# A change to a kernel

A Trainium2 kernel in raw Bass for eight cores. Each change is traced through the code before it is run; then its result is given, and at the end why.

## The inputs

From the reference program:

~~~python
kernel_name = 'mk_seq_preln_d2_jaxref_1024_3ebe4b'
~~~

The reference program's inputs, by name, type and shape, before any split over the cores:

~~~text
L0_attn_x: float32 [8, 2048, 1024]
L0_attn_norm_scale: float32 [1024]
L0_attn_w_in: float32 [1024, 4256]
L0_attn_conv_weight: float32 [4, 2048]
L0_attn_conv_bias: float32 [2048]
L0_attn_A_log: float32 [32]
L0_attn_dt_bias: float32 [32]
L0_attn_w_out: float32 [2048, 1024]
L0_ffn_W1: float32 [4096, 1024]
L0_ffn_b1: float32 [4096]
L0_ffn_W2: float32 [1024, 4096]
L0_ffn_b2: float32 [1024]
L1_attn_Wq: float32 [1024, 1024]
L1_attn_Wk: float32 [1024, 1024]
L1_attn_Wv: float32 [1024, 1024]
L1_attn_Wg: float32 [1024, 1024]
L1_attn_bg: float32 [1024]
L1_attn_Wo: float32 [1024, 1024]
L1_ffn_w_gate: int32 [3072, 1024]
L1_ffn_w_up: int32 [3072, 1024]
L1_ffn_w_down: int32 [1024, 3072]
~~~

## The kernel

This version passes the check below. Parts that the changes do not touch are left out, as marked.

~~~python
from contextlib import ExitStack
import numpy as np
import concourse.bass as bass
import concourse.mybir as mybir
from concourse.bass_utils import run_bass_kernel_spmd
from concourse.alu_op_type import AluOpType as ALU
F32 = mybir.dt.float32
BF16 = mybir.dt.bfloat16
I32 = mybir.dt.int32
AF = mybir.ActivationFunctionType
AX = mybir.AxisListType
D = 1024
T = 2048
DI = 2048
NH = 32
KC = 8
TILE = 512
# ... lines 18 to 30 left out
def phase_A(nc, main, G):
    ntiles = T // TILE
    NQ = 4
    NG = 6
    NS = 8
    NU = 50
    P = Scope(nc, main, "pA_")
    xr, sid, sidb = G["xr"], G["sid"], G["sidb"]
    def ext(name, shape):
        return nc.dram_tensor(name, shape, F32, kind="ExternalInput").ap()
    W = ext("A_W", [NU, 128, 1024])
    convT = ext("A_convT", [128, 64])
    cbT = ext("A_cbT", [128, 16])
    nscT = ext("A_nscT", [128, 8])
    alog = ext("A_alog", [NH, 1])
    dtbias = ext("A_dtbias", [NH, 1])
    late = ext("A_late", [128, TILE])
# ... lines 48 to 54 stand in the diff
    rstd = P.sb("rstd", [128, TILE], F32)
    rms = P.sb("rms", [128, TILE], F32)
    ptmp = [P.sb(f"ptmp{i}", [128, TILE], F32) for i in range(2)]
    sbm = [P.sb(f"sbm{i}", [128, TILE + 4], BF16) for i in range(4)]
    halo = P.sb("halo", [128, 64], BF16)
# ... lines 60 to 62 left out
    Xd = [P.sb(f"Xd{i}", [128, 16 * 192], BF16) for i in range(2)]
    X2 = P.sb("X2", [128, DI], BF16)
    eb = [P.sb(f"eb{i}", [128, TILE], F32) for i in range(2)]
    CE = [P.sb(f"CE{i}", [128, TILE], BF16) for i in range(4)]
    Rh = P.sb("Rh", [72, NH * 128], BF16)
# ... lines 68 to 70 left out
    ring = [P.sb(f"ring{i}", [128, 1024], BF16) for i in range(NS)]
    R0 = P.sb("R0", [NH, TILE], F32)
    R1 = P.sb("R1", [NH, TILE], F32)
    R2 = P.sb("R2", [NH, TILE], F32)
    R3 = P.sb("R3", [NH, TILE], F32)
# ... lines 76 to 78 left out
    msb = P.sb("msb", [128, 320], F32)
    BT = P.sb("BT", [128, 256], BF16)
    eLd = P.sb("eLd", [NH, 64], F32)
    slate = P.sb("slate", [128, TILE], BF16)
    spick = P.sb("spick", [NH, 16], F32)
    shalf = P.sb("shalf", [NH, 128], F32)
    ones32 = P.sb("ones32", [NH, 128], F32)
    zero32 = P.sb("zero32", [NH, 1], F32)
    scw = P.sb("scw", [128, 64], F32)
    scb = P.sb("scb", [128, 16], F32)
    snsc = P.sb("snsc", [128, 8], F32)
    salog = P.sb("salog", [NH, 1], F32)
    sdtb = P.sb("sdtb", [NH, 1], F32)
    negA = P.sb("negA", [NH, 1], F32)
    epsr = P.sb("epsr", [128, 1], F32)
    U = Scope(nc, main, "pAu_")
# ... lines 95 to 97 left out
    U = Scope(nc, main, "pAv_")
    xq = [U.sb(f"xq{i}", [128, TILE], BF16) for i in range(4)]
    t1 = [U.sb(f"t1_{i}", [128, TILE], F32) for i in range(2)]
    U.close()
    eps = G["eps"]
    onesD = G["onesD"]
    U = Scope(nc, main, "pAp_")
    bank = [U.ps(f"bank{i}", [128, 512], F32) for i in range(8)]
    U.close()
    U = Scope(nc, main, "pAq_")
    bankb = [U.ps(f"bankb{i}", [128, 1024], BF16) for i in range(8)]
# ... lines 109 to 116 stand in the diff
    CASTS = (0, 2, 6, 10, 18, 34)
    def nth_E(m):
# ... lines 119 to 124 stand in the diff
            return S["p_pj"], 18 * i + u + 1
        if u < 34:
            return S["p_gt"], 16 * i + u - 17
        return S["p_o" if u % 2 else "p_w"], 8 * i + (u - 34) // 2 + 1
    def bcast(ap, shape, axis):
        return ap.unsqueeze(axis).broadcast_to(shape)
    def sp(e):
        xv = xr[:].rearrange("p (c t) -> p c t", c=KC)
        xi = G["x_in"].rearrange("(c p) t -> p c t", p=128)
        e.dma_start(xv[:, 0:4, 0:TILE], xi[:, 0:4, 0:TILE]).then_inc(S["d_x0"], 16)
        e.dma_start(xv[:, 4:8, 0:TILE], xi[:, 4:8, 0:TILE]).then_inc(S["d_x0b"], 16)
        for i in range(ntiles):
            for u in range(NU):
                n = NU * i + u
                if i == 0 and u in CASTS:
                    e.wait_ge(S["d_c%d" % CASTS.index(u)], 16)
                if u == 18:
                    e.wait_ge(S["v_dt"], 10 * i + 8)
# ... lines 143 to 146 left out
                    for l in range(2):
                        for q in range(NQ):
                            e.dma_start(Rh[64 + 2 * q + l:65 + 2 * q + l, :].rearrange("l (h t) -> l h t", h=NH),
                                        Lst[32 * l:32 * l + 32, q * 128:(q + 1) * 128]).then_inc(S["d_L"], 16)
                if u == 24 and i + 1 < ntiles:
                    e.dma_start(xv[:, :, (i + 1) * TILE:(i + 2) * TILE],
                                xi[:, :, (i + 1) * TILE:(i + 2) * TILE]).then_inc(S["d_x%d" % (i + 1)], 16)
                if n >= NS:
                    e.wait_ge(*unit_used(n - NS))
                e.dma_start(ring[n % NS][:], wt[u]).then_inc(S["d_w%d" % (n % NS)], 16)
    def norm_sums(e, i, j):
        n = 16 * i + j
        if n >= 4:
            e.wait_ge(S["p_st"], n - 3)
        e.activation(xq[n % 4][:], x_tile(i, j // 2), AF.Square if j % 2 else AF.Copy).then_inc(S["a_xq"], 1)
    def norm_scales(e, i):
        b = 6 * i
        e.wait_ge(S["p_st"], 16 * i + 15)
        if i > 0:
            e.wait_ge(S["g_res"], 24 * i)
            e.wait_ge(S["v_xn"], 16 * i)
        e.activation(mean[:], stat[0][:, 0:TILE], AF.Copy).then_inc(S["a_ln"], 1)
        e.wait_ge(S["a_ln"], b + 1)
        e.activation(rms[:], mean[:], AF.Square).then_inc(S["a_ln"], 1)
        e.wait_ge(S["v_ln"], 4 * i + 1)
        e.activation(rstd[:], var[:], AF.Ln, bias=eps[:, 0:1]).then_inc(S["a_ln"], 1)
        e.wait_ge(S["a_ln"], b + 3)
        e.activation(rstd[:], rstd[:], AF.Exp, scale=-0.5).then_inc(S["a_ln"], 1)
# ... lines 175 to 184 left out
    def gate_silu(e, i, j):
        n = 16 * i + j
        r = 21 + j if j < NG else j - NG
        e.wait_ge(S["p_gt"], n + 1)
        if n >= NG:
            e.wait_ge(S["v_yg"], n - NG + 1)
        e.activation(sg[n % NG][:], bank[r % 6][:, 0:TILE], AF.Silu).then_inc(S["a_gt"], 1)
# ... lines 192 to 213 left out
    def act(e):
# ... lines 215 to 230 left out
        for i in range(ntiles):
# ... lines 232 to 240 left out
            e.activation(R1[:], R1[:], AF.Exp, scale=-1.0).then_inc(S["a_dt"], 1)
            e.wait_ge(S["a_dt"], 7 * i + 3)
            e.activation(R1[:], R1[:], AF.Ln, bias=1.0).then_inc(S["a_dt"], 1)
            e.wait_ge(S["p_pj"], 18 * i + 2)
            if i > 0:
                e.wait_ge(S["g_CE"], 16 * i)
            e.activation(C2[:], bank[1][:, 0:TILE], AF.Copy).then_inc(S["a_pj"], 1)
            for c in range(16):
                n = 16 * i + c
                src = bank[(2 + c) % 6]
                e.wait_ge(S["p_pj"], 18 * i + 3 + c)
                if n >= 4:
                    e.wait_ge(S["v_cv"], 5 * (n - 3))
                e.activation(sbm[n % 4][:, 3:3 + TILE], src[:, 0:TILE], AF.Copy).then_inc(S["a_cx"], 1)
                if n >= 2:
                    e.wait_ge(S["a_cv"], n - 1)
                e.activation(cvt[n % 2][:], src[:, 0:TILE], AF.Identity, scale=scw[:, 4 * c + 3:4 * c + 4],
                             bias=scb[:, c:c + 1]).then_inc(S["a_pj"], 1)
                if c == 1:
                    e.wait_ge(S["v_dt"], 10 * i + 7)
                    if i > 0:
                        e.wait_ge(S["p_E"], 48 * i)
                        e.wait_ge(S["d_L"], 128 * i)
                    e.activation(Lst[0:32, :], R2[:], AF.Copy, scale=-1.0).then_inc(S["a_dt"], 1)
                    e.activation(R1[:], R2[:], AF.Exp).then_inc(S["a_dt"], 1)
                if c == 2:
                    e.wait_ge(S["v_dt"], 10 * i + 9)
                    e.activation(R3[:], R3[:], AF.Exp).then_inc(S["a_dt"], 1)
# ... lines 269 to 271 left out
            e.wait_ge(S["p_ms"], 2 * i + 1)
            if i > 0:
                e.wait_ge(S["p_sU"], 4 * i)
            e.activation(BT[:], bankb[2][:, 0:256], AF.Copy).then_inc(S["a_bt"], 1)
            for j in range(NG):
                gate_silu(e, i, j)
            for p in range(4):
                exp_L(e, i, p)
            for m in range(32):
# ... lines 281 to 284 left out
                if m >= 2 and m % 2 == 0 and m // 2 + 3 < 16:
                    exp_L(e, i, m // 2 + 3)
                if m >= 3 and m % 2 == 1:
                    y_out(e, i, (m - 3) // 2)
                if m % 8 == 5 and 4 * i + m // 8 < 4 * ntiles - 1:
# ... lines 290 to 301 stand in the diff
        b = 4 * i
        e.wait_ge(S["p_st"], 16 * i + 16)
        e.wait_ge(S["a_ln"], 6 * i + 2)
        e.tensor_tensor(var[:], stat[1][:, 0:TILE], rms[:], ALU.subtract).then_inc(S["v_ln"], 1)
        e.wait_ge(S["a_ln"], 6 * i + 4)
        e.tensor_tensor(rms[:], rstd[:], rstd[:], ALU.mult).then_inc(S["v_ln"], 1)
        e.wait_ge(S["v_ln"], b + 2)
        e.tensor_tensor(var[:], rms[:], var[:], ALU.mult).then_inc(S["v_ln"], 1)
        e.wait_ge(S["a_ln"], 6 * i + 6)
# ... lines 311 to 324 stand in the diff
        e.wait_ge(S["a_dt"], 7 * i + 2)
        e.tensor_scalar(R0[:], R0[:], sdtb[:, 0:1], 0.0, ALU.add, ALU.max).then_inc(S["v_dt"], 1)
        e.wait_ge(S["a_dt"], 7 * i + 4)
        e.wait_ge(S["v_dt"], b + 1)
        e.tensor_tensor(R0[:], R0[:], R1[:], ALU.add).then_inc(S["v_dt"], 1)
        e.wait_ge(S["v_dt"], b + 2)
        e.tensor_scalar(R1[:], R0[:], negA[:, 0:1], None, ALU.mult, ALU.bypass).then_inc(S["v_dt"], 1)
        e.wait_ge(S["v_dt"], b + 3)
        for q in range(NQ):
            e.tensor_tensor_scan(R2[:, q * 128:(q + 1) * 128], ones32[:], R1[:, q * 128:(q + 1) * 128],
                                 zero32[:, 0:1], ALU.mult, ALU.add).then_inc(S["v_dt"], 1)
    def dt_second(e, i):
        e.wait_ge(S["a_dt"], 7 * i + 5)
        e.wait_ge(S["v_dt"], 10 * i + 7)
        e.scalar_tensor_tensor(Lst[32:64, :], R2[:], -1.0, Lst[0:32, :], ALU.mult,
                               ALU.subtract).then_inc(S["v_dt"], 1)
        L4 = R2[:].rearrange("p (q t) -> p q t", q=NQ)
        e.tensor_tensor(R3[:].rearrange("p (q t) -> p q t", q=NQ), L4[:, :, 127:128].broadcast_to([NH, NQ, 128]),
                        L4, ALU.subtract).then_inc(S["v_dt"], 1)
        e.wait_ge(S["a_dt"], 7 * i + 6)
        e4 = R1[:].rearrange("p (q t) -> p q t", q=NQ)
        e.tensor_tensor(eLd[:].rearrange("p (q j) -> p q j", q=NQ), bcast(spick[:], [NH, NQ, 16], 1),
                        e4[:, :, 127:128].broadcast_to([NH, NQ, 16]), ALU.mult).then_inc(S["v_dt"], 1)
    def conv(e, i, c):
# ... lines 349 to 352 left out
        e.tensor_copy(src[:, 0:3], hal).then_inc(S["v_cv"], 1)
        e.wait_ge(S["a_cx"], n + 1)
        e.wait_ge(S["a_pj"], 18 * i + 3 + c)
        for k in range(3):
            e.wait_ge(S["v_cv"], b + 1 + k)
# ... lines 358 to 383 stand in the diff
        e.memset(epsr[:], 1e-6)
        e.memset(halo[:], 0.0)
        e.memset(state[:], 0.0)
        e.memset(Xd[0][:], 0.0)
# ... lines 388 to 396 stand in the diff
        for i in range(ntiles):
            dt_first(e, i)
            for c in range(16):
                conv(e, i, c)
                if c == 0:
                    dt_second(e, i)
            e.wait_ge(S["p_ms"], 2 * i + 1)
            if i > 0:
                e.wait_ge(S["g_dec"], 4 * i)
            e.tensor_copy(msb[:], bank[0][:, 0:320]).then_inc(S["v_ms"], 1)
# ... lines 407 to 413 stand in the diff
                e.wait_ge(S["a_E"], 48 * i + nth_E(m) + 1)
                if 32 * i + m >= 4:
                    e.wait_ge(S["p_y"], 32 * i + m - 3)
                e.tensor_tensor(Mb[m % 4][:].rearrange("p (h t) -> p h t", h=4),
                                Ef[m % 3][:].rearrange("p (h t) -> p h t", h=4),
                                bcast(Gm[:, q * 128:(q + 1) * 128], [128, 4, 128], 1),
                                ALU.mult).then_inc(S["v_M"], 1)
                if g == 2:
                    e.wait_ge(S["p_sU"], n + 1)
                    e.wait_ge(S["g_dec"], n + 1)
# ... lines 424 to 431 stand in the diff
                hj = hb[:, j * TILE:(j + 1) * TILE]
# ... lines 433 to 459 stand in the diff
                tmp = ptmp[c % 2]
                if c == 0:
                    e.wait_ge(S["a_ln"], 6 * i + 4)
                e.tensor_tensor(tmp[:], x_tile(i, c), mean[:], ALU.subtract).then_inc(S["g_res"], 1)
                e.wait_ge(S["g_res"], b + 1)
                e.tensor_tensor(tmp[:], tmp[:], rstd[:], ALU.mult).then_inc(S["g_res"], 1)
# ... lines 466 to 472 stand in the diff
                q = pc // 4
                n = 4 * i + q
                if pc % 4 == 2:
                    e.wait_ge(S["v_ms"], 2 * i + 1)
                    if n >= 1:
                        e.wait_ge(S["v_st"], 2 * n)
                        e.wait_ge(S["a_sb"], 2 * n)
# ... lines 480 to 490 stand in the diff
                e.tensor_tensor(CE[m % 4][:].rearrange("p (j t) -> p j t", j=4),
                                eb[m % 2][:].rearrange("p (j t) -> p j t", j=4),
                                bcast(C2[:, q * 128:(q + 1) * 128], [128, 4, 128], 1),
                                ALU.mult).then_inc(S["g_CE"], 1)
    def norm_pe(e, i, j):
        e.wait_ge(S["a_xq"], 16 * i + j + 1)
        e.matmul(stat[j % 2][:, 0:TILE], onesD[:], xq[(16 * i + j) % 4][:], start=(j < 2),
                 stop=(j >= 14)).then_inc(S["p_st"], 1)
    def project(e, i, u, dst):
        n = NU * i + u
        e.wait_ge(S["d_w%d" % (n % NS)], 16 * (n // NS + 1))
        for k in range(KC):
            op = e.matmul(dst[:, 0:TILE], ring[n % NS][:, k * 128:(k + 1) * 128], xn[:, k * TILE:(k + 1) * TILE],
# ... lines 504 to 508 left out
    def exponents(e, i, m):
# ... lines 510 to 512 left out
        e.matmul(bank[s % 2][:, 0:TILE], Lst[:, q * 128:(q + 1) * 128], Rh[:, g * 512:(g + 1) * 512],
                 start=True, stop=False)
        e.matmul(bank[s % 2][:, 0:TILE], sidb[:], slate[:], start=False, stop=True).then_inc(S["p_E"], 1)
    def rows_L(e, i, p):
# ... lines 517 to 519 left out
        for k in range(4):
            j = 4 * b + k
            op = e.matmul(bank[s % 2][:, k * 128:(k + 1) * 128], Rh[0:64, j * 256 + 64:j * 256 + 192],
                          Lst[0:64, q * 128:(q + 1) * 128], start=True, stop=True)
        op.then_inc(S["p_E"], 1)
    def transposes(e, i, q):
        for c in range(16):
            op = e.transpose(bankb[4 + c // 8][:, (c % 8) * 128:(c % 8 + 1) * 128],
                             hb[:, c * TILE + q * 128:c * TILE + (q + 1) * 128], sidb[:])
            if c % 8 == 7:
                op.then_inc(S["p_hT"], 1)
    def pe(e):
        id32 = sid[0:32, 0:32]
        e.wait_ge(S["v_ini"], 1)
        for j in range(16):
            norm_pe(e, 0, j)
        for i in range(ntiles):
            e.wait_ge(S["v_xn"], 16 * (i + 1))
            for u in range(18):
# ... lines 539 to 545 stand in the diff
            e.wait_ge(S["a_dt"], 7 * i + 7)
            for q in range(NQ):
                e.transpose(bank[0][:, q * 32:(q + 1) * 32], R0[:, q * 128:(q + 1) * 128], id32)
                e.transpose(bank[0][:, 128 + q * 32:160 + q * 32], R3[:, q * 128:(q + 1) * 128], id32)
            e.matmul(bank[0][:, 256:320], shalf[:], eLd[:], start=True, stop=True)
            for q in range(NQ):
                op = e.transpose(bankb[2][:, q * 64:(q + 1) * 64], Bq[:, q * 128:(q + 1) * 128], sidb[0:64, 0:64])
            op.then_inc(S["p_ms"], 1)
# ... lines 554 to 556 left out
            op.then_inc(S["p_ms"], 1)
            for j in range(NG):
                if j < 3:
                    e.wait_ge(S["a_pj"], 18 * i + 16 + j)
                elif j < 5:
                    e.wait_ge(S["v_ms"], 2 * i + j - 2)
                else:
                    e.wait_ge(S["a_bt"], i + 1)
                project(e, i, 18 + j, bank[(21 + j) % 6]).then_inc(S["p_gt"], 1)
            e.wait_ge(S["a_gt"], 16 * i + NG)
            e.wait_ge(S["a_cv"], 16 * (i + 1))
# ... lines 568 to 574 stand in the diff
            e.wait_ge(S["d_L"], 128 * (i + 1))
            for m in range(32):
                q, g = divmod(m, 8)
                n = 4 * i + q
                if m == 0:
# ... lines 580 to 589 stand in the diff
                    for b in range(2):
                        for half in range(2):
                            op = e.matmul(bank[6 + b][64 * half:64 * half + 64, 0:512], BT[:, q * 64:(q + 1) * 64],
                                          xv[:, 8 * b:8 * b + 8, half, :], start=True, stop=True)
                    op.then_inc(S["p_sU"], 1)
                    if n > 0:
                        e.wait_ge(S["a_sb"], 2 * n)
# ... lines 597 to 600 left out
                for k in range(2):
# ... lines 602 to 605 left out
                    e.matmul(dst, Xd[n % 2][:, j * 192:j * 192 + 128], M[:, 256 * k:256 * k + 128],
                             start=True, stop=False)
                    e.matmul(dst, Xd[n % 2][:, j * 192 + 64:j * 192 + 192], M[:, 256 * k + 128:256 * k + 256],
# ... lines 609 to 617 left out
                if g == 2 and q < 3:
                    e.wait_ge(S["v_X"], 2 * n + 2)
                    transposes(e, i, q + 1)
            for j in range(NG, 16):
# ... lines 622 to 624 left out
                elif r < 4:
                    e.wait_ge(S["a_y"], 16 * (i + 1))
                elif r < 6:
                    e.wait_ge(S["v_X"], 8 * (i + 1))
                else:
                    e.wait_ge(S["a_gt"], 16 * i + j - 5)
                project(e, i, 18 + j, bank[r % 6]).then_inc(S["p_gt"], 1)
                if i + 1 < ntiles and r < 8:
                    if r == 0:
                        e.wait_ge(S["v_st"], 8 * (i + 1))
                    norm_pe(e, i + 1, 2 * r)
                    norm_pe(e, i + 1, 2 * r + 1)
# ... lines 637 to 644 stand in the diff
                    for f in range(8):
# ... lines 646 to 652 stand in the diff
    return dict(sp=sp, act=act, dve=dve, pool=pool, pe=pe, end=[(S["v_o"], 8 * ntiles)])
def norm_tensors(P, G):
    return dict(onesD=G["onesD"], eps=G["eps"], xq=P.sb("xq", [128, 16 * TILE], BF16),
                m2=P.sb("m2", [128, TILE], F32), var=P.sb("var", [128, TILE], F32),
                rstd=P.sb("rstd", [128, TILE], F32), t1=[P.sb(f"t1_{i}", [128, TILE], F32) for i in range(2)])
def norm_cast(e, S, i, j, xr, L):
    if j == 0 and i > 0:
        e.wait_ge(S["p_st"], 2 * i)
    c = j // 2
    e.activation(L["xq"][:, j * TILE:(j + 1) * TILE], xr[:, c * T + i * TILE:c * T + (i + 1) * TILE],
                 AF.Square if j % 2 else AF.Copy).then_inc(S["a_xq"], 1)
def norm_pe(e, S, i, L):
    for half in range(2):
        if half == 0 and i > 0:
            e.wait_ge(S["v_xn"], 16 * i)
        for c in range(KC):
            e.wait_ge(S["a_xq"], 16 * i + 2 * c + half + 1)
# ... lines 670 to 672 left out
        op.then_inc(S["p_st"], 1)
def norm_act(e, S, i, L):
    e.wait_ge(S["p_st"], 2 * i + 1)
# ... lines 676 to 679 left out
    if i > 0:
        e.wait_ge(S["v_xn"], 16 * i)
# ... lines 682 to 684 left out
def norm_dve(e, S, i, xr, L, xn, free):
    e.wait_ge(S["p_st"], 2 * i + 2)
# ... lines 687 to 689 left out
    e.tensor_tensor(L["var"][:], L["stat"][1][:, 0:TILE], L["m2"][:], ALU.subtract).then_inc(S["v_var"], 1)
    for c in range(KC):
        xc = xr[:, c * T + i * TILE:c * T + (i + 1) * TILE]
        n = 16 * i + 2 * c
        e.tensor_tensor(L["t1"][c % 2][:], xc, L["stat"][0][:, 0:TILE], ALU.subtract).then_inc(S["v_xn"], 1)
# ... lines 695 to 698 left out
        e.wait_ge(S["v_xn"], n + 1)
        e.tensor_tensor(xn[:, c * TILE:(c + 1) * TILE], L["t1"][c % 2][:], L["rstd"][:],
                        ALU.mult).then_inc(S["v_xn"], 1)
def phase_B(nc, main, G, before):
    ntiles = T // TILE
    FF = 4096
    NFC = FF // 128
    NS = 8
    P = Scope(nc, main, "pB_")
    xr = G["xr"]
    W = nc.dram_tensor("B_W", [32, 128, 2048], F32, kind="ExternalInput").ap()
    b1T = nc.dram_tensor("B_b1T", [128, NFC], F32, kind="ExternalInput").ap()
    b2T = nc.dram_tensor("B_b2T", [128, KC], F32, kind="ExternalInput").ap()
    wt = nc.dram_tensor("B_wt_scr", [32, 128, 2048], BF16).ap()
    L = norm_tensors(P, G)
    xn = [P.sb(f"xn{i}", [128, KC * TILE], BF16) for i in range(2)]
    hb = P.sb("hb", [128, NFC * TILE], BF16)
    ring = [P.sb(f"ring{i}", [128, 2048], BF16) for i in range(NS)]
# ... lines 717 to 728 left out
    S = P.sems("d_ini d_s0 d_s1 d_s2 d_s3 d_t0 d_t1 d_w0 d_w1 d_w2 d_w3 d_w4 d_w5 d_w6 d_w7 "
               "v_ini v_rd v_sc p_sc g_lt v_tn a_xq p_st a_m2 v_var a_rs v_xn p_h a_h p_w p_o v_o")
# ... lines 731 to 779 left out
    def act(e):
# ... lines 781 to 786 left out
        for i in range(ntiles):
            for fc in range(NFC):
# ... lines 789 to 791 left out
                e.wait_ge(S["p_h"], n + 1)
# ... lines 793 to 796 left out
    def pool(e):
        for sem, v in before:
            e.wait_ge(sem, v)
        for m in range(64):
            if m == 0:
                e.wait_ge(S["v_sc"], 3)
            e.wait_ge(S["d_s%d" % (m % 4)], 16 * (16 + m // 4 + 1))
            if m >= 2:
# ... lines 805 to 810 stand in the diff
        e.memset(onesf[:], 1.0).then_inc(S["v_ini"], 1)
        for m in range(64):
            e.wait_ge(S["d_s%d" % (m % 4)], 16 * (m // 4 + 1))
            e.reduce_sum(acc[:, m:m + 1], ws[m % 4][:], axis=AX.X,
                         apply_absolute_value=True).then_inc(S["v_rd"], 1)
        e.wait_ge(S["v_rd"], 64)
        e.reduce_sum(tot[:], acc[:].rearrange("p (w m) -> p w m", w=2), axis=AX.X).then_inc(S["v_sc"], 1)
        norm_dve(e, S, 0, xr, L, xn[0], None)
        e.wait_ge(S["p_sc"], 1)
        e.tensor_scalar(thr[:], pkm[0][:, 0:2], 1.0 / (FF * D), 1e-8, ALU.mult, ALU.max).then_inc(S["v_sc"], 1)
        e.wait_ge(S["v_sc"], 2)
        e.tensor_scalar(nthr[:], thr[:], -0.5, None, ALU.mult, ALU.bypass).then_inc(S["v_sc"], 1)
        e.tensor_scalar(thr[:], thr[:], 0.5, None, ALU.mult, ALU.bypass).then_inc(S["v_sc"], 1)
        e.wait_ge(S["v_sc"], 4)
        for m in range(64):
# ... lines 826 to 829 left out
            e.scalar_tensor_tensor(wtt[m % 2][:], ws[m % 4][:], thr[:, m // 32:m // 32 + 1], wlt[m % 2][:],
                                   ALU.is_gt, ALU.subtract).then_inc(S["v_tn"], 1)
        e.wait_ge(S["d_ini"], 32)
        for i in range(ntiles):
            if i + 1 < ntiles:
                free = (S["p_h"], 32 * i) if i > 0 else None
                norm_dve(e, S, i + 1, xr, L, xn[(i + 1) % 2], free)
            for dm in range(KC):
                xc = xr[:, dm * T + i * TILE:dm * T + (i + 1) * TILE]
                e.wait_ge(S["p_o"], 8 * i + dm + 1)
                e.scalar_tensor_tensor(xc, pkm[(40 * i + 32 + dm) % 6][:, 0:TILE], sb2[:, dm:dm + 1], xc,
                                       ALU.add, ALU.add).then_inc(S["v_o"], 1)
    def pe(e):
# ... lines 843 to 845 left out
        e.wait_ge(S["v_ini"], 1)
# ... lines 847 to 849 left out
        for i in range(ntiles):
            e.wait_ge(S["v_xn"], 16 * (i + 1))
            for fc in range(NFC):
                n = 32 * i + fc // 2
                if fc % 2 == 0:
                    e.wait_ge(S["d_w%d" % (n % NS)], 16 * (n // NS + 1))
# ... lines 856 to 876 left out
    return dict(sp=sp, act=act, dve=dve, pool=pool, pe=pe, end=[(S["v_o"], 8 * ntiles)])
def phase_C(nc, main, G, before):
    ntiles = T // TILE
    P = Scope(nc, main, "pC_")
    xr, onesD, eps = G["xr"], G["onesD"], G["eps"]
    W = G["cws"]
    cast = G["S_cast"]
    bgT = nc.dram_tensor("C_bgT", [128, KC], F32, kind="ExternalInput").ap()
    xn = P.sb("xn", [128, KC * T], BF16)
# ... lines 886 to 890 left out
    mean = P.sb("mean", [128, TILE], F32)
    var = P.sb("var", [128, TILE], F32)
    rstd = P.sb("rstd", [128, TILE], F32)
    t1 = [P.sb(f"t1_{i}", [128, TILE], F32) for i in range(2)]
# ... lines 895 to 897 left out
    U = Scope(nc, main, "pCu_")
# ... lines 899 to 902 left out
    U = Scope(nc, main, "pCw_")
# ... lines 904 to 906 left out
    U = Scope(nc, main, "pCx_")
# ... lines 908 to 911 left out
    bank = [P.ps(f"bank{i}", [128, 512], F32) for i in range(8)]
    kvb, stat, rb = bank[0:3], bank[3:5], bank[5:8]
    S = P.sems("d_bg d_k0 d_k1 d_v0 d_v1 d_q d_g d_o v_ini a_xq p_st a_ln v_ln v_xn "
               "p_kv v_k1 a_k v_k a_v p_acc a_kv p_q v_q1 a_q v_q p_den v_den a_z p_g a_g v_zg p_num v_o2 p_w v_w")
    def x_tile(i, c):
        return xr[:, c * T + i * TILE:c * T + (i + 1) * TILE]
    def xs(i, k):
        return xn[:, k * T + i * TILE:k * T + (i + 1) * TILE]
    def half_of(w, h):
        return w[:, 4096 * h:4096 * h + 4096]
    def block(w, k, fc):
        o = (fc // 4) * 4096 + k * 512 + (fc % 4) * 128
        return w[:, o:o + 128]
    def sp(e):
# ... lines 926 to 936 stand in the diff
            e.dma_start(half_of(Wg, h), W[3, h]).then_inc(S["d_g"], 16)
        e.wait_ge(S["p_kv"], 16 * ntiles)
        for h in range(2):
            e.dma_start(half_of(Wv, h), W[4, h]).then_inc(S["d_o"], 16)
    def norm_sums(e, i, j):
        n = 16 * i + j
        if n >= 8:
            e.wait_ge(S["p_st"], n - 7)
        e.activation(xq[n % 8][:], x_tile(i, j // 2), AF.Square if j % 2 else AF.Copy).then_inc(S["a_xq"], 1)
    def norm_scales(e, i):
        e.wait_ge(S["p_st"], 16 * i + 16)
        if i > 0:
            e.wait_ge(S["v_xn"], 16 * i)
        e.activation(mean[:], stat[0][:, 0:TILE], AF.Copy).then_inc(S["a_ln"], 1)
        e.wait_ge(S["a_ln"], 4 * i + 1)
        e.activation(rstd[:], mean[:], AF.Square).then_inc(S["a_ln"], 1)
        e.wait_ge(S["v_ln"], i + 1)
        e.activation(rstd[:], var[:], AF.Ln, bias=eps[:, 0:1]).then_inc(S["a_ln"], 1)
        e.wait_ge(S["a_ln"], 4 * i + 3)
        e.activation(rstd[:], rstd[:], AF.Exp, scale=-0.5).then_inc(S["a_ln"], 1)
    def act(e):
# ... lines 958 to 962 left out
        e.wait_ge(S["v_ini"], 1)
        for i in range(ntiles):
            for tc in range(4):
# ... lines 966 to 972 left out
                for half in range(2):
                    n = 16 * i + 4 * tc + 2 + half
                    e.wait_ge(S["p_kv"], n + 1)
# ... lines 976 to 986 left out
        e.wait_ge(S["v_ini"], 2)
# ... lines 988 to 1047 left out
        e.tensor_tensor(var[:], stat[1][:, 0:TILE], rstd[:], ALU.subtract).then_inc(S["v_ln"], 1)
    def norm_chunk(e, i, c):
        n = 16 * i + 2 * c
        e.tensor_tensor(t1[c % 2][:], x_tile(i, c), mean[:], ALU.subtract).then_inc(S["v_xn"], 1)
        if c == 0:
            e.wait_ge(S["a_ln"], 4 * i + 4)
        e.wait_ge(S["v_xn"], n + 1)
        e.tensor_tensor(xs(i, c), t1[c % 2][:], rstd[:], ALU.mult).then_inc(S["v_xn"], 1)
# ... lines 1056 to 1070 left out
    def dve(e):
# ... lines 1072 to 1092 left out
        for i in range(ntiles):
# ... lines 1094 to 1103 left out
            for j in range(KC):
                m = 8 * i + j
                e.wait_ge(S["p_den"], m + 1)
                e.tensor_scalar(zs[:, j * TILE:(j + 1) * TILE], bank[order("den", j) % 8][:, 0:TILE], 8.0, 8e-6,
                                ALU.mult, ALU.max).then_inc(S["v_den"], 1)
            for j in range(KC):
# ... lines 1110 to 1113 left out
                e.tensor_tensor(z, z, gT[:, j * TILE:(j + 1) * TILE], ALU.mult).then_inc(S["v_zg"], 1)
                e.wait_ge(S["v_zg"], m + 1)
                e.wait_ge(S["p_num"], m + 1)
                e.tensor_tensor(qb[:, j * TILE:(j + 1) * TILE], bank[order("num", j) % 8][:, 0:TILE], z,
                                ALU.mult).then_inc(S["v_o2"], 1)
            for dm in range(KC):
                e.wait_ge(S["p_w"], 8 * i + dm + 1)
                e.tensor_tensor(x_tile(i, dm), x_tile(i, dm), bank[order("out", dm) % 8][:, 0:TILE],
                                ALU.add).then_inc(S["v_w"], 1)
    def q_out(e, i, fc):
        m = 8 * i + fc
        e.wait_ge(S["a_q"], m + 1)
        if i > 0 and fc == 0:
            e.wait_ge(S["p_w"], 8 * i)
        e.scalar_tensor_tensor(qb[:, fc * TILE:(fc + 1) * TILE], bank[order("q", fc) % 8][:, 0:TILE], 0.0,
                               et[m % 3][:], ALU.max, ALU.add).then_inc(S["v_q"], 1)
# ... lines 1130 to 1135 stand in the diff
            e.wait_ge(S["a_ln"], 4 * (i - 1) + 1)
        e.wait_ge(S["a_xq"], 16 * i + j + 1)
        e.matmul(stat[j % 2][:, 0:TILE], onesD[:], xq[(16 * i + j) % 8][:], start=(j < 2),
                 stop=(j >= 14)).then_inc(S["p_st"], 1)
    def kv_sums(e, i, tc):
# ... lines 1141 to 1148 left out
    def pe(e):
# ... lines 1150 to 1153 left out
        for i in range(ntiles):
            e.wait_ge(S["v_xn"], 16 * (i + 1))
            for tc in range(4):
                for s in range(4):
# ... lines 1158 to 1172 left out
                    op.then_inc(S["p_kv"], 1)
# ... lines 1174 to 1226 left out
def phase_D(nc, main, G, before):
    ntiles = T // TILE
    HID = 3072
    NFC = HID // 128
    NU, ND = 5, 3
    P = Scope(nc, main, "pD_")
    xr, x_out = G["xr"], G["x_out"]
    x_out_r = x_out.rearrange("(c p) t -> p c t", p=128)
    xr_r = xr[:].rearrange("p (c t) -> p c t", c=KC)
    wgus, wds, C = G["wgus"], G["wds"], G["S_cast"]
    L = norm_tensors(P, G)
    xn = [P.sb(f"xn{i}", [128, KC * TILE], BF16) for i in range(2)]
    hb = P.sb("hb", [128, NFC * TILE], BF16)
    gs = [P.sb(f"gs{i}", [128, TILE], BF16) for i in range(3)]
    wu = [P.sb(f"wu{i}", [128, 2048], BF16) for i in range(NU)]
# ... lines 1242 to 1244 left out
    S = P.sems("d_u0 d_u1 d_u2 d_u3 d_u4 d_d0 d_d1 d_d2 d_fin a_xq p_st a_m2 v_var a_rs v_xn "
               "p_g p_u a_g v_h p_o v_o")
# ... lines 1247 to 1249 left out
    def bank_free(e, n):
        if n >= 6:
            i, r = divmod(n - 6, 56)
            if r >= 48:
                e.wait_ge(S["v_o"], 8 * i + r - 48 + 1)
            elif r % 2 == 0:
                e.wait_ge(S["a_g"], 24 * i + r // 2 + 1)
            else:
                e.wait_ge(S["v_h"], 24 * i + r // 2 + 1)
# ... lines 1259 to 1268 stand in the diff
                if fc == 10 and i > 0:
                    e.wait_ge(S["v_o"], 8 * i)
                    e.dma_start(x_out_r[:, :, (i - 1) * TILE:i * TILE],
                                xr_r[:, :, (i - 1) * TILE:i * TILE]).then_inc(S["d_fin"], 16)
            if i == 0:
                e.wait_ge(C["d_cd"], 64)
            for dm in range(KC):
                n = 8 * i + dm
                if n >= ND:
                    e.wait_ge(S["p_o"], n - ND + 1)
                e.dma_start(wd[n % ND][:], wds[dm]).then_inc(S["d_d%d" % (n % ND)], 16)
        for dm in range(KC):
            e.wait_ge(S["v_o"], 8 * (ntiles - 1) + dm + 1)
            e.dma_start(x_out_r[:, dm, T - TILE:T], xr_r[:, dm, T - TILE:T]).then_inc(S["d_fin"], 16)
# ... lines 1283 to 1304 left out
    def dve(e):
# ... lines 1306 to 1308 left out
        for i in range(ntiles):
            for fc in range(NFC):
# ... lines 1311 to 1313 left out
                if fc == 0 and i > 0:
                    e.wait_ge(S["p_o"], 8 * i)
                e.tensor_tensor(hb[:, fc * TILE:(fc + 1) * TILE], gs[n % 3][:],
                                bank(56 * i + 2 * fc + 1)[:, 0:TILE], ALU.mult).then_inc(S["v_h"], 1)
# ... lines 1318 to 1320 left out
            for dm in range(KC):
                xc = xr[:, dm * T + i * TILE:dm * T + (i + 1) * TILE]
                e.wait_ge(S["p_o"], 8 * i + dm + 1)
                e.scalar_tensor_tensor(xc, bank(56 * i + 48 + dm)[:, 0:TILE], s2, xc,
                                       ALU.mult, ALU.add).then_inc(S["v_o"], 1)
    def pe(e):
# ... lines 1327 to 1329 left out
        for i in range(ntiles):
            e.wait_ge(S["v_xn"], 16 * (i + 1))
            for fc in range(NFC):
                n = 24 * i + fc
                e.wait_ge(S["d_u%d" % (n % NU)], 16 * (n // NU + 1))
                for half in range(2):
                    m = 56 * i + 2 * fc + half
                    bank_free(e, m)
                    for k in range(KC):
                        op = e.matmul(bank(m)[:, 0:TILE],
                                      wu[n % NU][:, half * 1024 + k * 128:half * 1024 + (k + 1) * 128],
                                      xn[i % 2][:, k * TILE:(k + 1) * TILE], start=(k == 0), stop=(k == KC - 1))
# ... lines 1342 to 1344 left out
            for dm in range(KC):
                n = 8 * i + dm
                m = 56 * i + 48 + dm
                e.wait_ge(S["d_d%d" % (n % ND)], 16 * (n // ND + 1))
                bank_free(e, m)
                for fc in range(NFC):
                    if dm == 0:
# ... lines 1352 to 1354 left out
                op.then_inc(S["p_o"], 1)
    P.close()
    return dict(sp=sp, act=act, dve=dve, pool=pool, pe=pe, end=[(S["v_o"], 8 * ntiles)])
def build_fused(phases=PHASES):
# ... lines 1359 to 1361 left out
    x_in = nc.dram_tensor("x_in", [D, T], F32, kind="ExternalInput").ap()
    identf = nc.dram_tensor("identf", [128, 128], F32, kind="ExternalInput").ap()
    x_out = nc.dram_tensor("x_out", [D, T], F32, kind="ExternalOutput").ap()
    xr = P.sb("xr", [128, KC * T], F32)
    sid = P.sb("sid", [128, 128], F32)
    sidb = P.sb("sidb", [128, 128], BF16)
    onesD = P.sb("onesD", [128, 128], BF16)
    eps = P.sb("eps", [128, 1], F32)
    S = P.sems("d_id v_init d_fin")
    wgu = nc.dram_tensor("D_wgu", [24, 128, 2048], I32, kind="ExternalInput").ap()
    wd = nc.dram_tensor("D_wd", [8, 128, 3072], I32, kind="ExternalInput").ap()
# ... lines 1373 to 1388 stand in the diff
        if name not in phases:
            continue
        part = make(nc, main, G) if name == "A" else make(nc, main, G, done)
        done = part["end"]
        parts.append(part)
    block = main.enter_context(nc.Block())
    @block.sync
    def _(e):
        e.dma_start(sid[:], identf).then_inc(S["d_id"], 16)
# ... lines 1398 to 1411 left out
    def _(e):
        e.wait_ge(S["d_id"], 16)
        e.tensor_copy(sidb[:], sid[:])
# ... lines 1415 to 1430 left out
def _units_A(w_in, w_out):
    pad = np.zeros((D, 32), np.float32)
    B, C = w_in[:, 4128:4192], w_in[:, 4192:4256]
# ... lines 1434 to 1449 left out
def _prep_inputs(inputs):
# ... lines 1451 to 1457 left out
    com = dict(
        A_W=_units_A(np.asarray(inputs["L0_attn_w_in"], f32), np.asarray(inputs["L0_attn_w_out"], f32)),
# ... lines 1460 to 1469 left out
        B_W=_units_B(np.asarray(inputs["L0_ffn_W1"], f32), np.asarray(inputs["L0_ffn_W2"], f32)),
# ... lines 1471 to 1491 left out
~~~

## The check

Each version is built for the chip and then run in the instruction-level simulator with its race detector on. The run must end, and the outputs must be finite and agree with the reference within bounds. A version can fail by a data race, a semaphore race, a deadlock, NaN or inf, wrong values, a read of memory that it has not written, or a refusal by the build. The simulator fills memory that was never written with NaN and refuses most reads of bytes that still belong to an earlier tile. The race detector takes semaphore waits and drains, with what follows from them, as order. Queue order serves between TensorE's matmuls and transposes, except in the row-tile case below; on another engine it does not order a compute instruction's write after an earlier compute instruction's read, whatever the distance. It also counts as data races, when nothing orders them, two engines on one PSUM bank and 32-partition quadrant, reads included; two matmuls from different row tiles of one tiling mode into one bank and quadrant; and two Pool instructions in which different Q7 cores both read or both write the same 16 partitions, the cores being counted from each operand's start partition. A wait on an engine's compute instruction covers its earlier compute instructions. Most reads of SBUF or PSUM bytes last written under another tensor's name are refused, padding included.

## Change 1, to the kernel above

~~~diff
--- before.py
+++ after.py
@@ -48,7 +48,7 @@
     lrow = ext("A_lrow", [8, TILE])
     pick = ext("A_pick", [NH, 16])
     halfs = ext("A_half", [NH, 128])
-    wt = nc.dram_tensor("A_wt_scr", [NU, 128, 1024], BF16).ap()
+    wt = nc.dram_tensor("A_wt_scr", [NU, 128, 1024 + 32], BF16).ap()[:, :, 0:1024]
     xn = P.sb("xn", [128, KC * TILE], BF16)
     mean = P.sb("mean", [128, TILE], F32)
     var = P.sb("var", [128, TILE], F32)
@@ -109,8 +109,8 @@
     U.close()
     stat = bank[6:8]
     S = P.sems("d_ini d_late d_x0 d_x0b d_x1 d_x2 d_x3 d_c0 d_c1 d_c2 d_c3 d_c4 d_c5 d_w0 d_w1 d_w2 d_w3 d_w4 d_w5 d_w6 d_w7 "
-               "d_L g_sel v_ini a_eA v_eA a_xq p_st a_ln v_ln v_xn g_res "
-               "p_pj a_pj a_cx v_cv a_cv a_dt v_dt p_ms v_ms a_bt p_gt a_gt p_hT v_X v_X2 g_X2 p_sU v_st a_sb g_dec "
+               "d_L v_sel v_ini a_eA v_eA a_xq p_st a_ln v_ln v_xn g_res "
+               "p_pj a_pj a_cx v_cv a_cv a_dt v_dt p_ms v_ms a_bt p_gt a_gt p_hT v_X v_X2 p_sU v_st a_sb g_dec "
                "p_E a_E v_M p_y a_y g_CE v_yg p_w p_o v_o")
     def x_tile(i, c):
         return xr[:, c * T + i * TILE:c * T + (i + 1) * TILE]
@@ -119,6 +119,8 @@
         return 4 + m + max(0, min((m - 1) // 2, 12))
     def nth_eL(p):
         return p if p < 4 else 7 + 3 * (p - 4)
+    def out_bank(dm):
+        return bank[(10 + dm) % 6] if dm < 6 else bank[dm]
     def unit_used(n):
         i, u = divmod(n, NU)
         if u < 18:
@@ -290,12 +292,12 @@
                     state_cast(e, i, m // 8)
             y_out(e, i, 15)
             for j in range(NG, 16):
-                gate_silu(e, i, j)
                 if i + 1 < ntiles and j < NG + 8:
                     if j == NG:
                         e.wait_ge(S["d_x%d" % (i + 1)], 16)
                     norm_sums(e, i + 1, 2 * (j - NG))
                     norm_sums(e, i + 1, 2 * (j - NG) + 1)
+                gate_silu(e, i, j)
             if i + 1 < ntiles:
                 norm_scales(e, i + 1)
     def norm_dve(e, i):
@@ -311,14 +313,19 @@
         e.tensor_tensor(rms[:], rstd[:], var[:], ALU.mult).then_inc(S["v_ln"], 1)
         if i > 0:
             e.wait_ge(S["p_gt"], 16 * i)
-        for c in range(KC):
-            n = 16 * i + 2 * c
-            e.tensor_tensor(t1[c % 2][:], x_tile(i, c), mean[:], ALU.subtract).then_inc(S["v_xn"], 1)
-            if c == 0:
-                e.wait_ge(S["v_ln"], b + 4)
-            e.wait_ge(S["v_xn"], n + 1)
-            e.scalar_tensor_tensor(xn[:, c * TILE:(c + 1) * TILE], t1[c % 2][:], snsc[:, c:c + 1], rms[:],
-                                   ALU.mult, ALU.mult).then_inc(S["v_xn"], 1)
+    def norm_chunk(e, i, c):
+        n = 16 * i + 2 * c
+        e.tensor_tensor(t1[c % 2][:], x_tile(i, c), mean[:], ALU.subtract).then_inc(S["v_xn"], 1)
+        if c == 0:
+            e.wait_ge(S["v_ln"], 4 * i + 4)
+        e.wait_ge(S["v_xn"], n + 1)
+        e.scalar_tensor_tensor(xn[:, c * TILE:(c + 1) * TILE], t1[c % 2][:], snsc[:, c:c + 1], rms[:],
+                               ALU.mult, ALU.mult).then_inc(S["v_xn"], 1)
+    def add_out(e, i, dm):
+        if dm == 0:
+            e.wait_ge(S["g_res"], 24 * (i + 1))
+        e.wait_ge(S["p_o"], 8 * i + dm + 1)
+        e.tensor_tensor(x_tile(i, dm), x_tile(i, dm), out_bank(dm)[:, 0:TILE], ALU.add).then_inc(S["v_o"], 1)
     def dt_first(e, i):
         b = 10 * i
         e.wait_ge(S["a_pj"], 18 * i + 1)
@@ -358,26 +365,26 @@
             e.scalar_tensor_tensor(cvt[n % 2][:], src[:, k:k + TILE], scw[:, 4 * c + k:4 * c + k + 1], cvt[n % 2][:],
                                    ALU.mult, ALU.add).then_inc(S["v_cv"], 1)
         e.tensor_copy(hal, src[:, TILE:TILE + 3]).then_inc(S["v_cv"], 1)
-    def x_out_of_psum(e, i, q):
+    def x_out_of_psum(e, i, q, hh):
         n = 4 * i + q
-        if n >= 2:
+        if hh == 0 and n >= 2:
             e.wait_ge(S["p_y"], 8 * (n - 1))
-        if n >= 1:
+        e.wait_ge(S["p_hT"], 2 * n + hh + 1)
+        xv = Xd[n % 2][:].rearrange("p (j k c) -> p j k c", j=16, k=3)
+        dt = msb[:, q * 32 + 16 * hh:q * 32 + 16 * hh + 16].rearrange("p (j f) -> p j f", f=2)
+        e.tensor_tensor(xv[:, 8 * hh:8 * hh + 8, 0:3:2, :],
+                        bankb[4 + hh][:].rearrange("p (j f c) -> p j f c", j=8, f=2),
+                        bcast(dt, [128, 8, 2, 64], 3), ALU.mult).then_inc(S["v_X"], 1)
+    def x_decayed(e, i, q, hh):
+        n = 4 * i + q
+        if hh == 0 and n >= 1:
             e.wait_ge(S["p_sU"], n)
+        e.wait_ge(S["v_X"], 2 * n + hh + 1)
         xv = Xd[n % 2][:].rearrange("p (j k c) -> p j k c", j=16, k=3)
-        for hh in range(2):
-            e.wait_ge(S["p_hT"], 2 * n + hh + 1)
-            dt = msb[:, q * 32 + 16 * hh:q * 32 + 16 * hh + 16].rearrange("p (j f) -> p j f", f=2)
-            e.tensor_tensor(xv[:, 8 * hh:8 * hh + 8, 0:3:2, :],
-                            bankb[4 + hh][:].rearrange("p (j f c) -> p j f c", j=8, f=2),
-                            bcast(dt, [128, 8, 2, 64], 3), ALU.mult).then_inc(S["v_X"], 1)
-        e.wait_ge(S["v_X"], 2 * n + 1)
-        x_decayed(e, q, 0, xv).then_inc(S["v_X2"], 1)
-    def x_decayed(e, q, hh, xv):
         ed = msb[:, 128 + q * 32 + 16 * hh:128 + q * 32 + 16 * hh + 16].rearrange("p (j f) -> p j f", f=2)
-        return e.tensor_tensor(X2[:, 1024 * hh:1024 * hh + 1024].rearrange("p (j f c) -> p j f c", j=8, f=2),
-                               xv[:, 8 * hh:8 * hh + 8, 0:3:2, :],
-                               bcast(ed, [128, 8, 2, 64], 3), ALU.mult)
+        e.tensor_tensor(X2[:, 1024 * hh:1024 * hh + 1024].rearrange("p (j f c) -> p j f c", j=8, f=2),
+                        xv[:, 8 * hh:8 * hh + 8, 0:3:2, :],
+                        bcast(ed, [128, 8, 2, 64], 3), ALU.mult).then_inc(S["v_X2"], 1)
     def dve(e):
         e.memset(ones32[:], 1.0)
         e.memset(zero32[:], 0.0)
@@ -388,9 +395,15 @@
         e.memset(Xd[1][:], 0.0)
         e.memset(stateb[0][:], 0.0)
         e.memset(stateb[1][:], 0.0).then_inc(S["v_ini"], 1)
+        for l in range(2):
+            r = slice(32 * l, 32 * l + 32)
+            e.tensor_copy(Rh[r, :].rearrange("k (h t) -> k h t", h=NH),
+                          bcast(sid[r, r], [32, NH, 128], 2)).then_inc(S["v_sel"], 1)
         e.wait_ge(S["d_ini"], 112)
         e.wait_ge(S["v_ini"], 1)
         norm_dve(e, 0)
+        for c in range(KC):
+            norm_chunk(e, 0, c)
         e.wait_ge(S["a_eA"], 1)
         e.tensor_scalar(negA[:], negA[:], -1.0, None, ALU.mult, ALU.bypass).then_inc(S["v_eA"], 1)
         e.wait_ge(S["v_eA"], 1)
@@ -407,7 +420,10 @@
             e.wait_ge(S["p_ms"], 2 * i + 2)
             e.tensor_copy(Gm[:], bank[1][:, 0:TILE]).then_inc(S["v_ms"], 1)
             e.wait_ge(S["v_ms"], 2 * i + 2)
-            x_out_of_psum(e, i, 0)
+            for hh in range(2):
+                x_out_of_psum(e, i, 0, hh)
+            for hh in range(2):
+                x_decayed(e, i, 0, hh)
             for m in range(32):
                 q, g = divmod(m, 8)
                 n = 4 * i + q
@@ -424,8 +440,10 @@
                     for b in range(2):
                         e.tensor_tensor(state[:, 512 * b:512 * b + 512], state[:, 512 * b:512 * b + 512],
                                         bank[6 + b][:, 0:512], ALU.add).then_inc(S["v_st"], 1)
-                if g == 4 and q < 3:
-                    x_out_of_psum(e, i, q + 1)
+                if g in (3, 4) and q < 3:
+                    x_out_of_psum(e, i, q + 1, g - 3)
+                if g in (5, 6) and q < 3:
+                    x_decayed(e, i, q + 1, g - 5)
             e.wait_ge(S["a_y"], 16 * (i + 1))
             for j in range(16):
                 e.wait_ge(S["a_gt"], 16 * i + j + 1)
@@ -433,27 +451,22 @@
                 e.tensor_tensor(hj, hj, sg[(16 * i + j) % NG][:], ALU.mult).then_inc(S["v_yg"], 1)
             if i + 1 < ntiles:
                 norm_dve(e, i + 1)
-            e.wait_ge(S["g_res"], 24 * (i + 1))
-            for dm in range(KC):
-                e.wait_ge(S["p_o"], 8 * i + dm + 1)
-                e.tensor_tensor(x_tile(i, dm), x_tile(i, dm), bank[(10 + dm) % 6][:, 0:TILE],
-                                ALU.add).then_inc(S["v_o"], 1)
+                for c in range(KC):
+                    norm_chunk(e, i + 1, c)
+                    if c >= 5:
+                        add_out(e, i, c - 5)
+            for dm in range(3 if i + 1 < ntiles else 0, KC):
+                add_out(e, i, dm)
     def pool(e):
-        ends = CASTS[1:] + (NU,)
+        ends = CASTS[1:]
         e.dma_start(wt[0:2], W[0:2]).then_inc(S["d_c0"], 16)
         e.wait_ge(S["d_x0b"], 16)
         e.dma_start(wt[2:6], W[2:6]).then_inc(S["d_c1"], 16)
         e.dma_start(wt[6:10], W[6:10]).then_inc(S["d_c2"], 16)
         e.dma_start(Lst[64:72, :], lrow).then_inc(S["d_late"], 16)
         e.dma_start(slate[:], late).then_inc(S["d_late"], 16)
-        for k in range(3, 6):
+        for k in range(3, 5):
             e.dma_start(wt[CASTS[k]:ends[k]], W[CASTS[k]:ends[k]]).then_inc(S["d_c%d" % k], 16)
-        e.wait_ge(G["d_id"], 16)
-        for l in range(2):
-            r = slice(32 * l, 32 * l + 32)
-            e.tensor_copy(Rh[r, :].rearrange("k (h t) -> k h t", h=NH),
-                          bcast(sid[r, r], [32, NH, 128], 2)).then_inc(S["g_sel"], 1)
-            e.wait_ge(S["g_sel"], l + 1)
         for i in range(ntiles):
             for c in range(KC):
                 b = 24 * i + 3 * c
@@ -466,7 +479,8 @@
                 e.wait_ge(S["g_res"], b + 2)
                 e.wait_ge(S["v_xn"], 16 * i + 2 * c + 1)
                 e.tensor_tensor(x_tile(i, c), x_tile(i, c), tmp[:], ALU.add).then_inc(S["g_res"], 1)
-            G["cast_CD"](e, i)
+            if i == 0:
+                e.dma_start(wt[34:50], W[34:50]).then_inc(S["d_c5"], 16)
             e.wait_ge(S["a_pj"], 18 * i + 2)
             for pc in range(16):
                 m = 16 * i + pc
@@ -480,11 +494,6 @@
                     sv = state[:].rearrange("p (j c) -> p j c", j=16)
                     e.tensor_tensor(sv, sv, bcast(msb[:, 256 + 16 * q:272 + 16 * q], [128, 16, 64], 2),
                                     ALU.mult).then_inc(S["g_dec"], 1)
-                    e.wait_ge(S["v_X"], 2 * n + 2)
-                    if n >= 1:
-                        e.wait_ge(S["p_sU"], n)
-                    xv = Xd[n % 2][:].rearrange("p (j k c) -> p j k c", j=16, k=3)
-                    x_decayed(e, q, 1, xv).then_inc(S["g_X2"], 1)
                 e.wait_ge(S["a_E"], 48 * i + nth_eL(pc) + 1)
                 if m >= 4:
                     e.wait_ge(S["p_y"], 2 * m - 6)
@@ -539,7 +548,7 @@
                 if u >= 6:
                     e.wait_ge(S["a_pj"], 18 * i + u - 5)
                 elif i > 0:
-                    e.wait_ge(S["v_o"], 8 * i - 5 + u)
+                    e.wait_ge(S["v_o"], 8 * (i - 1) + (u + 2) % 6 + 1)
                 project(e, i, u, bank[u % 6]).then_inc(S["p_pj"], 1)
             e.wait_ge(S["a_pj"], 18 * i + 15)
             e.wait_ge(S["v_dt"], 10 * i + 10)
@@ -568,7 +577,7 @@
             transposes(e, i, 0)
             e.wait_ge(S["v_dt"], 10 * i + 8)
             if i == 0:
-                e.wait_ge(S["g_sel"], 2)
+                e.wait_ge(S["v_sel"], 2)
                 e.wait_ge(S["d_late"], 32)
             for p in range(4):
                 rows_L(e, i, p)
@@ -580,10 +589,11 @@
                     exponents(e, i, 0)
                     exponents(e, i, 1)
                 if g == 0:
-                    e.wait_ge(S["v_X2"], n + 1)
-                    e.wait_ge(S["g_X2"], n + 1)
+                    e.wait_ge(S["v_X2"], 2 * n + 2)
                     if q == 0:
                         e.wait_ge(S["v_ln"], 4 * i + 1)
+                        if i > 0:
+                            e.wait_ge(S["v_o"], 8 * i)
                     else:
                         e.wait_ge(S["v_st"], 2 * n)
                     xv = X2[:].rearrange("p (j f c) -> p j f c", j=16, f=2)
@@ -637,8 +647,11 @@
             for dm in range(KC):
                 if dm < 6:
                     e.wait_ge(S["a_gt"], 16 * i + 11 + dm)
+                elif i + 1 < ntiles:
+                    e.wait_ge(S["v_ln"], 4 * (i + 1) + 1)
+                    e.wait_ge(S["a_ln"], 6 * (i + 1) + 1)
                 else:
-                    e.wait_ge(S["v_o"], 8 * i + dm - 5)
+                    e.wait_ge(S["v_st"], 8 * (i + 1))
                 for half in range(2):
                     n = NU * i + 34 + 2 * dm + half
                     e.wait_ge(S["d_w%d" % (n % NS)], 16 * (n // NS + 1))
@@ -646,7 +659,7 @@
                         j = 8 * half + f
                         if dm == 0:
                             e.wait_ge(S["v_yg"], 16 * i + j + 1)
-                        op = e.matmul(bank[(10 + dm) % 6][:, 0:TILE], ring[n % NS][:, f * 128:(f + 1) * 128],
+                        op = e.matmul(out_bank(dm)[:, 0:TILE], ring[n % NS][:, f * 128:(f + 1) * 128],
                                       hb[:, j * TILE:(j + 1) * TILE], start=(j == 0), stop=(j == 15))
                     op.then_inc(S["p_w" if half == 0 else "p_o"], 1)
     P.close()
@@ -805,6 +818,10 @@
                 e.wait_ge(S["v_tn"], m - 1)
             e.tensor_scalar(wlt[m % 2][:], ws[m % 4][:], nthr[:, m // 32:m // 32 + 1], None, ALU.is_lt,
                             ALU.bypass).then_inc(S["g_lt"], 1)
+        for i, ws_i in enumerate(((0,), (1,), (2, 3), (4,))):
+            e.wait_ge(S["p_h"], 32 * i + 8)
+            for w in ws_i:
+                G["cast_C"](e, w)
     def dve(e):
         for sem, v in before:
             e.wait_ge(sem, v)
@@ -926,11 +943,12 @@
         for sem, v in before:
             e.wait_ge(sem, v)
         e.dma_start(sbg[:], bgT).then_inc(S["d_bg"], 16)
-        e.wait_ge(cast["d_cc"], 80)
+        e.wait_ge(cast["d_cc"], 32)
         e.dma_start(half_of(Wk, 0), W[0, 0]).then_inc(S["d_k0"], 16)
         e.dma_start(half_of(Wk, 1), W[0, 1]).then_inc(S["d_k1"], 16)
         e.dma_start(half_of(Wv, 0), W[1, 0]).then_inc(S["d_v0"], 16)
         e.dma_start(half_of(Wv, 1), W[1, 1]).then_inc(S["d_v1"], 16)
+        e.wait_ge(cast["d_cc"], 80)
         for h in range(2):
             e.dma_start(half_of(Wq, h), W[2, h]).then_inc(S["d_q"], 16)
         for h in range(2):
@@ -1130,6 +1148,9 @@
     def pool(e):
         for sem, v in before:
             e.wait_ge(sem, v)
+        for i in range(4):
+            e.wait_ge(S["p_kv"], 12 + 16 * i)
+            G["cast_D"](e, i)
     def norm_pe(e, i, j):
         if j == 0 and i > 0:
             e.wait_ge(S["v_ln"], i)
@@ -1259,10 +1280,11 @@
     def sp(e):
         for sem, v in before:
             e.wait_ge(sem, v)
-        e.wait_ge(C["d_cgu"], 64)
         for i in range(ntiles):
             for fc in range(NFC):
                 n = 24 * i + fc
+                if i == 0 and fc % 6 == 0:
+                    e.wait_ge(C["d_cgu"], 16 * (fc // 6 + 1))
                 if n >= NU:
                     e.wait_ge(S["p_u"], n - NU + 1)
                 e.dma_start(wu[n % NU][:], wgus[fc]).then_inc(S["d_u%d" % (n % NU)], 16)
@@ -1373,16 +1395,16 @@
     wgus = nc.dram_tensor("D_wgu_scr", [24, 128, 2048], BF16).ap()
     wds = nc.dram_tensor("D_wd_scr", [8, 128, 3072], BF16).ap()
     cw = nc.dram_tensor("C_W", [5, 2, 128, 4096], F32, kind="ExternalInput").ap()
-    cws = nc.dram_tensor("C_W_scr", [5, 2, 128, 4096], BF16).ap()
+    cws = nc.dram_tensor("C_W_scr", [5, 2, 128, 4096 + 64], BF16).ap()[:, :, :, 0:4096]
     S_cast = P.sems("d_cgu d_cd d_cc")
     G = dict(xr=xr, sid=sid, sidb=sidb, onesD=onesD, eps=eps,
              x_in=x_in, d_id=S["d_id"], x_out=x_out, wgus=wgus, wds=wds, cws=cws, S_cast=S_cast)
-    def cast_CD(e, i):
-        for w in ((0,), (1,), (2,), (3, 4))[i]:
-            e.dma_start(cws[w], cw[w]).then_inc(S_cast["d_cc"], 16)
+    def cast_C(e, w):
+        e.dma_start(cws[w], cw[w]).then_inc(S_cast["d_cc"], 16)
+    def cast_D(e, i):
         e.dma_start(wgus[6 * i:6 * i + 6], wgu[6 * i:6 * i + 6]).then_inc(S_cast["d_cgu"], 16)
         e.dma_start(wds[2 * i:2 * i + 2], wd[2 * i:2 * i + 2]).then_inc(S_cast["d_cd"], 16)
-    G["cast_CD"] = cast_CD
+    G["cast_C"], G["cast_D"] = cast_C, cast_D
     done = [(S["v_init"], 1)]
     parts = []
     for name, make in (("A", phase_A), ("B", phase_B), ("C", phase_C), ("D", phase_D)):
~~~

### Trace

1. Hunks in order.
- `wt` and `cws` get padded DRAM rows and are sliced back to 1024 and 4096.
- The semaphore list replaces `g_sel` with `v_sel` and drops `g_X2`.
- `out_bank(dm)` sends dm 6 and 7 to banks 6 and 7.
- ACT issues `norm_sums` before `gate_silu`.
- `norm_dve` is split, giving `norm_chunk`, and `add_out` is new.
- `x_out_of_psum` and `x_decayed` are split by half, all on DVE.
- The `Rh` selector copies move from Pool to DVE.
- DVE mixes `norm_chunk(i+1)` with `add_out(i)`.
- Pool issues the cast of `wt[34:50]` inside tile 0 and loses its half of X2.
- PE waits change for `v_o`, `v_sel`, `v_X2`, banks 6/7.
- The casts for C move to phase B's pool, and those for D to phase C's pool.
- Phase C's sp waits `d_cc` at 32 and then 80. Phase D's sp waits `d_cgu` at 16, 32, 48, 64.

2. Padded scratch. `wt[u]` is now 128 rows of 1024 bf16 at pitch 1056. The cast writes the same slice that `e.dma_start(ring[n % NS][:], wt[u])` reads, so the pad is never read. `cws[w]` has shape [2,128,4096], equal to `cw[w]`, and `W[0, 0]` is [128,4096]. Shapes agree. The casting DMAs stay on Pool, where the Trainium skill puts casts.

3. Cast ranges. `ends` is (2, 6, 10, 18, 34); `range(3, 5)` covers 10:18 and 18:34, and tile 0 adds 34:50 on `d_c5`. Does sp at u = 34 close a cycle? Pool reaches that DMA after 24 residual steps, which need `a_ln` 4 and `v_xn` up to 15. Those come from the norm of tile 0, fed by `d_x0` and `d_x0b` ahead of the loop. No weight is needed, so no cycle.

4. `Rh` on DVE. It reads `sid`, and the removed Pool code waited on `d_id`. The DVE lines printed have no such wait. The printed init block does `e.wait_ge(S["d_id"], 16)` followed by `tensor_copy(sidb[:], sid[:])`, but its decorator is left out. The semaphore name `v_init`, and the fact that Pool needed its own wait, point to DVE. In that case the queue has already stopped on `d_id`. PE waits `v_sel` 2 before `rows_L`. Operands start at partitions 0 and 32 on both sides, which is legal.

5. ACT order. At r = 0, `norm_sums` for n = 16(i+1) needs `p_st` n-3, met by the previous tile. At r = 2, n = 16(i+1)+4 needs `p_st` 16(i+1)+1, given by PE's r = 0 pair, which needs only `a_xq` and the gate project of j = 6. At r = 7, n = 16(i+1)+14 needs +11, the r = 5 pair; PE's r = 6 project asks `a_gt` 16i+7, already issued. No cycle arises.

6. Output banks. dm 0..5 use banks 4, 5, 0, 1, 2, 3. The next tile's u writes bank u, whose reader is dm = (u+2)%6: u = 0 waits `8*(i-1)+3`, u = 4 waits `8*(i-1)+1`. Both match. Banks 6/7 hold `stat` of tile i+1; dm 6 waits `v_ln` 4(i+1)+1 (stat[1] read) and `a_ln` 6(i+1)+1 (stat[0] read). In the last tile `v_st` 32 covers the state adds. The first state matmul of the next tile waits `v_o` 8i, after all eight adds.

7. DVE order around these waits. For i = 0: the yg loop, `norm_dve(1)`, chunks 0..5, `add_out(0,0)`, chunk 6, `add_out(0,1)`, chunk 7, `add_out(0,2)`, and then 3..7. PE's dm 6 needs `v_ln` 5, issued before any add. `add_out` for dm 0 needs `p_o` 1, behind gates and yg only. PE's next tile needs `v_xn` 32, reached after dm 1. There is no circle. The rewrite of `t1[0]` at c = 2 follows the wait `v_xn` n+1 of c = 1, i.e. 16i+3, which covers the read numbered 16i+2.

8. Xd and X2. Writing Xd for chunk n needs its readers of chunk n-2 finished: `p_y` 8(n-1) covers PE. DVE's own x_decayed reads are covered because PE waited `v_X2` 2(n-2)+2 before those matmuls. X2 waits `p_sU` n, then `v_X` 2n+hh+1. PE waits 2n+2, two increments a chunk, so 32 at the end. For q+1 at g = 3, transposes were issued at PE's g = 2 and need only v_M of g = 2, already issued. The rewrite of `msb` waits `p_ms` 2i+1, which PE gives after the last `v_X2` wait of the previous tile. Closed.

9. Pool's lost waits, `v_X` and `p_sU`. They guarded only X2 and Xd. `g_dec` still has `v_st` 2n and `a_sb` 2n before touching state.

10. Casts of C. Phase B's pool waits `p_h` at 8, 40, 72, 104 of 128, which are reachable. It issues w = 0; 1; 2 and 3; 4, each `.then_inc(S_cast["d_cc"], 16)`. Between them Pool waits only on `p_h`, never on `d_cc`. So all five DMAs may be in flight together, with 80 increments on one semaphore.

11. Which increments can meet `e.wait_ge(cast["d_cc"], 32)` in phase C? The wait stands before `half_of(Wk, 0), W[0, 0]`, meant for w = 0 and 1. By then `before` gives only phase B's `v_o` 32, which says nothing about cast completion. Nothing makes w = 0 and w = 1 land first: the Trainium skill's DMA page says one queue does not order completion, nothing orders DMAs across the 16 engines, and two DMAs in flight on one semaphore can fill each other's count. Increments of w = 2 and 3 can carry the count to 32 while w = 0 is unfinished. The old wait took the full 80, which is unambiguous.

12. The same in phase D. Four `wgus` casts add to `d_cgu`, and `e.wait_ge(C["d_cgu"], 16 * (fc // 6 + 1))` asks 16 at fc = 0. Pool in phase C spaces the casts by `p_kv` 12, 28, 44, 60, again without waiting for completion. A later cast's 16 can meet the first wait. Only the fc = 18 wait for 64 is complete; `d_cd` still waits the full 64.

13. Could spacing in time save it? The gap between casts is a `p_h` count on PE, with no edge from a finished DMA. The values may well come out right in a run, but the detector works from waits. Elsewhere in the printed code, casts awaited separately have their own semaphores (`d_c0` to `d_c5`), while a shared one such as `d_late` is awaited at its full total.

14. Weighing. Phase A's changes close, with the `d_id` order resting on a hidden decorator. The partial waits on `d_cc` at 32, then on `d_cgu`, can be met by different increments on any schedule the detector considers. The unordered read of `cws` is the consequence of the same wait. The forecast is a semaphore race, first at phase C's wait on `d_cc`; the doubt is whether the detector counts same-queue DMAs as ordered.

Verdict before the run: it fails with a semaphore race (chance of passing: 24 in 100).

### Result

The version failed with a semaphore race.

~~~text
SemaphoreRace: SP (I-1187) waits for semaphore $105 d_cc >= 32, which can be met by Pool (I-8653) (incremented it to 16), Pool (I-8655) (incremented it to 32) and also by Pool (I-8658) (incremented it to 64), Pool (I-8660) (incremented it to 80): on hardware the wait may pass after either.
~~~

## Trying a fix

Step 11 found it: SP's `d_cc` wait for 32 is meant for w = 0 and 1, while w = 3 and 4, at 64 and 80, can also meet it. Pool needs a completion wait before w = 2. Step 12's `d_cgu` needs one before each later cast.

~~~diff
--- before.py
+++ after.py
@@ -1401,6 +1401,10 @@
              x_in=x_in, d_id=S["d_id"], x_out=x_out, wgus=wgus, wds=wds, cws=cws, S_cast=S_cast)
     def cast_C(e, w):
+        if w == 2:
+            e.wait_ge(S_cast["d_cc"], 32)
         e.dma_start(cws[w], cw[w]).then_inc(S_cast["d_cc"], 16)
     def cast_D(e, i):
+        if i > 0:
+            e.wait_ge(S_cast["d_cgu"], 16 * i)
         e.dma_start(wgus[6 * i:6 * i + 6], wgu[6 * i:6 * i + 6]).then_inc(S_cast["d_cgu"], 16)
         e.dma_start(wds[2 * i:2 * i + 2], wd[2 * i:2 * i + 2]).then_inc(S_cast["d_cd"], 16)
~~~

Pool issues w = 2 only after both counted casts have landed, so every later increment follows those that SP counts. The same holds at 16, 32 and 48 on `d_cgu`; the waits for 80 and 64 take full totals. The new waits depend only on DMAs already issued, so no cycle forms, and no semaphore is added. The remaining risk is a hidden second fault, chiefly `sid` on DVE or the reordered phase A. Chance of passing: 86 in 100.

The patched version passed the check.

The run confirms that completion waits in `cast_C` and `cast_D` clear the race; neither hunk was tested alone, and the patched version was not run on a chip. The patch cures the fault: the increments that a partial wait does not count now follow those it counts. It gives up the overlap of w = 2 and later with casts 0 and 1, and of each D group with the previous group's `wgus` cast. `sid` on DVE, named in the forecast, rests on a left-out decorator.

## Why change 1 failed

The deciding rule is on the Trainium skill's DMA page: DMAs in flight on one semaphore can fill each other's count, and queue order does not give completion. An increment outside the count is safe when it is ordered after the wait or after the counted increments. Before the change, sp's wait for the full 80 protected these lines. A chip is exposed as well: stale weights are possible (not run).

The trace in hindsight. The forecast was right, by the right cause. Steps 10 and 11 decided it. Three uses of "only" leave out waits that the code prints: step 5 omits `v_st` 8(i+1) before PE's r = 0 pair, step 7 omits the `d_w` waits before `p_o` 1, and step 8 omits `v_X` 2n+2 before the transposes; none of them closes a cycle. The doubt in step 14, whether same-queue DMAs count as ordered, is settled for the increments of these casts on `d_cc`: they do not. The second fault, step 12's `d_cgu` wait in phase D, is not named by the message; the patched version removes it by `e.wait_ge(S_cast["d_cgu"], 16 * i)`. Step 4 rested on a left-out decorator for `d_id`; the message is silent on it, and the patched version passed with those lines unchanged.

To carry over. When a wait for the full total of a semaphore shared by several DMAs is split into partial waits, check that each increment outside a partial count is ordered after that partial wait or after the increments that it counts. Pacing by another engine's progress gives neither order unless that progress itself follows one of them.
